# A change to a kernel

A Trainium2 kernel in raw Bass. Each change is traced through the code before it is run; then its result is given, and at the end why.

## The kernel

This version passes the check below. Parts that the changes do not touch are left out, as marked.

~~~python
from contextlib import ExitStack
import numpy as np
import concourse.bass as bass
from concourse import mybir
ALU = mybir.AluOpType
ACT = mybir.ActivationFunctionType
AX = mybir.AxisListType
F32 = mybir.dt.float32
BF16 = mybir.dt.bfloat16
I32 = mybir.dt.int32
U32 = mybir.dt.uint32
F16 = mybir.dt.float16
P = 128
T = 2048
NT = T // P
D = 256
DC = D // P
H = 16
DH = D // H
HG = 4
NG = H // HG
GW = HG * DH
E = 32
INTER = 128
G = 8
EG = E // G
TOPK_G = 4
TOPK = 6
ROUTE_SCALE = 2.5
EPS = 1e-5
SLOT_TILES = T * TOPK // P + E
SLOTS = SLOT_TILES * P
ATTN_SCALE = DH ** -0.5
TERMS = 6
KQ = TERMS * DH
KM = KQ + 3
CH = 512
NCH = T // CH
TPC = CH // P
QT4 = NT // 4
NB = 4
FT = 4
XR = 8
HOT = 4
XW = D + E
AHEAD = 4
TOKENS_FROM, TOKENS_TO = 8, 50
EXPERTS_AT = (1, NCH - 1)
PROJECT_FROM = 146
VW = 32
MASKED = -1e30
SATURATED = 16.6355
GONE = -1e30
SENTINEL = 1e38
PICKED = 2e38
C_QK, C_V, C_G, C_U, C_L = 0, 2 * D, 3 * D, 4 * D, 5 * D
C_END = C_L + E
EARLY, LATE = slice(0, QT4), slice(QT4, NT)
SPLIT = 3
SLOT_TERM = ((0, 0, 1, 1, 0, 2), (0, 1, 0, 1, 2, 0))
COLS = 2 * D // P
STORES = 2 * TERMS * 2
ROUTE_PIECES, SLOT_PIECES = 13, 14
def strips(g, c):
    return [("mx", g, c, t, j, p) for t in range(TPC * c, TPC * c + TPC) for j in range(HG // 2) for p in range(c + 1)]
def projections(tiles):
    order = [("oT", tiles[0])]
    for t in tiles:
        if t + 1 in tiles:
            order.append(("oT", t + 1))
        order.append(("oM", t))
    return order
def due(goals, at):
    upto = 0
    for (a0, n0), (a1, n1) in zip(goals, goals[1:]):
        if at > a0:
            upto = n0 + -(-(n1 - n0) * (min(at, a1) - a0) // (a1 - a0))
    return upto
def whole_order():
    key_blocks = [(g, c, kb) for g in range(NG) for c in range(NCH) for kb in range(TPC * (c + 1))]
    scores, score_goals = [], [(0, 0)]
    for c in range(1, NCH):
        scores += strips(0, c)
        score_goals.append((4 * (key_blocks.index((0, c, 0)) - 1), len(scores)))
    score_goals[-1] = (4 * (key_blocks.index((0, NCH - 1, 0)) - 1), len(scores))
    for g in range(1, NG):
        for c in range(NCH):
            scores += strips(g, c)
        score_goals.append((4 * (key_blocks.index((g, NCH - 1, 0)) - 2), len(scores)))
    tokens = [("tok", u) for u in range(NT // 2)]
    token_goals = [(0, 0), (4 * TOKENS_FROM, 0), (4 * TOKENS_TO, len(tokens))]
    ready = NT - TPC
    ends = projections(range(ready))
    end_goals = [(0, 0), (4 * PROJECT_FROM, 0), (4 * (len(key_blocks) - 1), len(ends))]
    chain = [("route", i) for i in range(ROUTE_PIECES)]
    chain += [("counts",), ("slots", 0), ("ranks",)] + [("slots", i) for i in range(1, 7)]
    chain += [("owner",)] + [("slots", i) for i in range(7, SLOT_PIECES)]
    order = []
    for step in strips(0, 0):
        order += [step, chain.pop(0)]
    opening = len(order)
    order += [("mc", 0, 0), ("mt", 0, 0)]
    fills = [[scores, score_goals, 0], [tokens, token_goals, 0], [ends, end_goals, 0]]
    later = []
    at = 0
    def some(everything=False):
        nonlocal at
        at += 1
        for fill in fills:
            steps, goals, done = fill
            upto = len(steps) if everything else max(done, due(goals, at))
            for step in steps[done:upto]:
                order.append(step)
                if step[0] == "mx" and step == strips(step[1], step[2])[-1]:
                    order.append(("mc", *step[1:3]))
                    later.append((at + 4, ("mt", *step[1:3])))
            fill[2] = upto
        for _ in range(2):
            if chain:
                order.append(chain.pop(0))
        for when, step in [x for x in later if x[0] <= at]:
            order.append(step)
            later.remove((when, step))
    def values(pending):
        order.append(("pv", *pending))
        if pending[2] == TPC * (pending[1] + 1) - 1:
            order.append(("oe", *pending[:2]))
            later.append((at + 4, ("ot", *pending[:2])))
            if pending[1] == NCH - 1:
                order.append(("v4", pending[0] + 1))
    pending = []
    for g, c, kb in key_blocks:
        if (g, c, kb) == (*EXPERTS_AT, 0):
            for block in pending:
                values(block)
            order.append(later.pop()[1])
            pending = []
            before = len(order)
        order.append(("st", g, c, kb, 0))
        some()
        order.append(("st", g, c, kb, 1))
        some()
        if len(pending) == 2:
            values(pending.pop(0))
        order.append(("st", g, c, kb, 2))
        some()
        order.append(("st", g, c, kb, 3))
        some()
        pending.append((g, c, kb))
    some(True)
    assert not later and not chain
    order += [("pv", *block) for block in pending] + [("oe", *pending[-1][:2]), ("ot", *pending[-1][:2])]
    return order[:opening], order[opening:before], order[before:] + projections(range(ready, NT))
def places(order, belongs):
    return {step: n for n, step in enumerate(step for step in order if belongs(step))}
def banks_in_turn(order):
    bank_of, last_in, free, n = {}, {}, [4, 5], 0
    for step in order:
        if step == ("slots", SLOT_PIECES - 1):
            free.insert(0, 7)
        elif for_scalar(step):
            b = free.pop(0)
            free.append(b)
            bank_of[step] = (b, last_in.get(b))
            last_in[b] = n
            n += 1
    return bank_of
def for_scalar(step):
    return step[0] == "st"
def for_vector(step):
    return step[0] in ("mx", "mt", "ot", "oT", "oM", "tok")
def parity(group):
    return group % 2
def layer(nc, x, wqkvT, sw1T, sw3T, gateT, sw2T, woutT, wexp, cos, sin, out):
    xn_dram = nc.dram_tensor("normed_rows", [T, XW], F32, kind="Internal").ap()
    term_rows = nc.dram_tensor("term_rows", [2, H, TERMS, DH, T], BF16, kind="Internal").ap()
    yg_dram = nc.dram_tensor("expert_rows", [SLOTS, D], F32, kind="Internal").ap()
    opening, early, late = whole_order()
    order = opening + early + late
    A_AT, D_AT = places(order, for_scalar), places(order, for_vector)
    A_BANK = banks_in_turn(order)
    PV_AT = places(order, lambda step: step[0] == "pv")
    OE_AT = places(order, lambda step: step[0] == "oe")
    MC_AT = places(order, lambda step: step[0] == "mc")
    with ExitStack() as ctx:
        def sb(name, shape, dt=F32):
            return ctx.enter_context(nc.sbuf_tensor(name, shape, dt))
        def sem(name):
            return ctx.enter_context(nc.semaphore(name))
        d_ring = [ctx.enter_context(nc.psum_tensor(f"vector_banks{i}", [P, 2, 512], F32)) for i in range(2)]
        bank = [d_ring[0][:, 0, :], d_ring[0][:, 1, :], d_ring[1][:, 0, :], d_ring[1][:, 1, :]]
        bank += [ctx.enter_context(nc.psum_tensor(f"bank{i}", [P, 512], F32)) for i in range(4, 8)]
        pv_bank, gu_bank = bank[6], bank[7]
        def carve(region, words):
            at = 0
            def take(shape, dt=F32):
                nonlocal at
# ... lines 198 to 211 left out
        QW = HG * T // 2
        EARLY_WORDS = 15360
        first_words = sb("at_first", [P, EARLY_WORDS])
        at_first = carve(first_words, EARLY_WORDS)
        before = carve(turned[:, 2 * QW:3 * QW], QW)
# ... lines 217 to 221 left out
        res = sb("res", [P, NT, D])
# ... lines 223 to 230 left out
        identb = sb("identb", [P, P], BF16)
# ... lines 232 to 259 left out
        lo_hot = [counting([P, TOPK, P], F16) for b in range(HOT)]
        hi_hot = [counting([P, TOPK, P], F16) for b in range(HOT)]
        row_i = routing([P, P], I32)
        count_from_0 = counting([P, P], F16)
        count_from_1 = counting([P, P], F16)
        token_i = routing([P, NT], I32)
        token = counting([P, NT])
        hi_i = routing([P, NT, TOPK], U32)
        hi = counting([P, NT, TOPK])
        lo1 = counting([P, NT, TOPK])
# ... lines 270 to 276 left out
        ends = sb("ends", [P, E])
# ... lines 278 to 284 left out
        slot_i = sb("slot_i", [P, NT, TOPK], U32)
        tok_i = sb("tok_i", [P, SLOT_TILES], U32)
        slot_w = sb("slot_w", [P, SLOT_TILES])
        tok_sum = sb("tok_sum", [P, SLOT_TILES])
        QK = turned[:, :].bitcast(BF16)
        def q_turned(rows, j, q0, w):
            return QK[rows, j * T + q0:j * T + q0 + w]
        def k_turned(par, rows, j, k0, w):
            at = (1 + par) * HG * T + j * T + k0
            return QK[rows, at:at + w]
        def term_bank(t, kind):
            at = 7 if kind else {NT - 2: 5, NT - 1: 4}.get(t, 0)
            return bank[at][:, 0:SPLIT * P].bitcast(BF16).rearrange("p (n a w) -> p n a w", a=2, w=P)
        V4 = sb("V4", [P, NT, HG, VW])
        more_probs = first_words[:, 0:2 * 2 * CH]
        PT = [half[:, i * 2 * CH:(i + 1) * 2 * CH].rearrange("p (h q) -> p h q", q=CH)
              for half, i in ((probs, 0), (probs, 1), (probs, 2), (probs, 3), (more_probs, 0), (more_probs, 1))]
        mask_q = sb("mask_q", [P, P], BF16)
        mask_k = sb("mask_k", [P, P], BF16)
        mpart = sb("mpart", [P, TPC, HG, NCH])
        mneg = sb("mneg", [P, TPC * HG])
        mrem = sb("mrem", [P, TPC * HG])
        mcat = sb("mcat", [P, TPC * HG, 3], BF16)
        oT = sb("oT", [P, CH])
        rden = sb("rden", [P, TPC, HG])
        wt = xn_all[:, 0:NB * 3, :].rearrange("p (b a) d -> p b (a d)", b=NB)
        wt_flat = xn_all[:, 0:NB * 3, :].rearrange("p a d -> p (a d)")
        xg = ffn([P, XR, XW])
        otT = [ffn([P, DC, P]) for b in range(2)]
        xgT = [ffn_probs([P, DC, P]) for b in range(2)]
        eth = [ffn_probs([P, INTER]) for b in range(2)]
        em = [ffn_probs([P, INTER]) for b in range(2)]
        eh = [ffn_probs([P, INTER]) for b in range(2)]
        ehT = [ffn_probs([P, P]) for b in range(2)]
        ysb = [ffn_probs([P, FT, D]) for b in range(2)]
        names = """x_in w_in tables_in w2_in xn_stored ident_made counts_made
            var_ready root_ready scales_ready xn_ready qk_ready xT_psum xT_ready proj_done rope_done proj_read act_ready hm_ready hT_psum hT_ready
            shared_done shared_added terms_made terms_turned terms_read terms_stored ones_made ones_in
            sig_exp pick_ready counted counts_read ranked ranks_read owner_ready owner_psum owner_row_ready plan_ready slots_ready
            routed weights_stored hot_made tok_ready slot_w_made
            vector_bank_full vector_bank_read scalar_bank_full scalar_bank_read
            v4_ready mcat_ready pv_done o_read
            exp_x_psum exp_x_ready gu_done gate_ready exp_h_ready exp_hT_psum exp_hT_ready y_done y_read weights_in written""".split()
        s = {n: sem(n) for n in names}
        rows_in = [sem(f"rows_in{b}") for b in range(XR)]
        q_in = [sem(f"q_in{c}") for c in range(NCH)]
        k_in = [[sem(f"k_in{b}_{c}") for c in range(NCH)] for b in range(2)]
        y_stored = [sem(f"y_stored{b}") for b in range(2)]
        combined = [sem(f"combined{b}") for b in range(AHEAD)]
        block = ctx.enter_context(nc.Block())
        @block.sync
        def _(sp):
            def load_x(tiles):
                sp.dma_start(res[:, tiles, :], x[tiles.start * P:tiles.stop * P, :].rearrange("(t p) d -> p t d", p=P)
                             ).then_inc(s["x_in"], 16)
# ... lines 340 to 350 left out
            sp.dma_start(QK[KQ:KM, HG * T:2 * HG * T].rearrange("p (a n) -> p a n", n=P),
                         onesb[0:KM - KQ, :].unsqueeze(1).to_broadcast([KM - KQ, HG * T // P, P])).then_inc(s["ones_made"], 16)
            def load_terms(kind, g, c):
                at, arrived = (0, q_in[c]) if kind == 0 else ((1 + parity(g)) * HG * T, k_in[parity(g)][c])
                sp.dma_start(QK[0:KQ, at:at + HG * T].rearrange("p (h q) -> p h q", q=T)[:, :, c * CH:(c + 1) * CH],
                             term_rows[kind, g * HG:(g + 1) * HG, :, :, c * CH:(c + 1) * CH].rearrange("h s d t -> (s d) h t")
                             ).then_inc(arrived, 16)
            def store_weights(quarter):
                sp.wait_ge(s["routed"], quarter + 1)
                rows = xn_dram[quarter * QT4 * P:(quarter + 1) * QT4 * P, :].rearrange("(t p) d -> p t d", p=P)
                sp.dma_start(rows[:, :, D:XW], wgt[:, quarter * QT4:(quarter + 1) * QT4, :]).then_inc(s["weights_stored"], 16)
            def used(g, c):
                sp.wait_ge(s["scalar_bank_full"], A_AT["st", g, c, TPC * (c + 1) - 1, HG - 1] + 1)
            for quarter in range(4):
                sp.wait_ge(s["xn_ready"], QT4 * (quarter + 1))
                rows = xn_dram[quarter * QT4 * P:(quarter + 1) * QT4 * P, :].rearrange("(t p) d -> p t d", p=P)
                sp.dma_start(rows[:, :, 0:D], xn_all[:, quarter * QT4:(quarter + 1) * QT4, :]).then_inc(s["xn_stored"], 16)
                if quarter:
                    store_weights(quarter - 1)
# ... lines 370 to 376 left out
                for kind in range(2):
                    load_terms(kind, 0, quarter)
            def load(e, b, first=False):
                if not first:
                    end = sp.value_load(ends_row[0:1, bass.ds(e - NB, 1)], min_val=1, max_val=SLOT_TILES + 1)
                if not first or b:
                    sp.wait_ge(s["weights_in"], 16 * e)
                if not first:
                    sp.wait_ge(s["y_done"], end)
                    e = sp.snap(e, min_val=0, max_val=E - 1)
                sp.dma_start(wt[:, b, :], wexp[bass.ds(e, 1), :, :].rearrange("e p n -> (e p) n")).then_inc(s["weights_in"], 16)
            sp.wait_ge(s["shared_added"], NT)
            for c in range(NCH):
                load_terms(1, 1, c)
            sp.wait_ge(s["ones_made"], 16)
            sp.dma_start(QK[KQ:KM, 2 * HG * T:3 * HG * T], QK[KQ:KM, HG * T:2 * HG * T]).then_inc(s["ones_in"], 16)
            store_weights(3)
            sp.wait_ge(s["plan_ready"], 1)
            sp.wait_ge(s["xn_stored"], 16 * 4)
            for b in range(NB):
                load(b, b, True)
# ... lines 398 to 413 left out
                used(2, c)
                load_terms(0, 3, c)
            for t in range(NT):
                sp.wait_ge(s["vector_bank_read"], D_AT["oM", t] + 1)
                sp.dma_start(out[t * P:(t + 1) * P, :], res[:, t, :]).then_inc(s["written"], 16)
            sp.wait_ge(s["written"], 16 * NT)
        @block.gpsimd
        def _(gp):
            gp.memset(V4[:, :, :, :], 0.0)
            gp.memset(ident[:, :], 0.0)
            gp.memset(identb[:, :], 0.0)
            gp.memset(mask_q[:, :], 0.0)
            gp.memset(mask_k[:, :], 0.0)
            gp.memset(triu[:, :], 1.0)
            gp.memset(onesb[:, :], 1.0)
            gp.memset(ones_e[:, :], 1.0)
            gp.memset(gx[:, :, G:], SENTINEL)
            gp.memset(ex[:, :, E:], SENTINEL)
            gp.iota(tile_i[:, :], [[0, 1]], base=0, channel_multiplier=P)
            gp.iota(row_i[:, :], [[1, P]], base=0, channel_multiplier=0)
            gp.iota(token_i[:, :], [[P, NT]], base=0, channel_multiplier=1)
            gp.drain()
            gp.tensor_copy(count_from_0[:, :], row_i[:, :])
            gp.tensor_copy(token[:, :], token_i[:, :])
            gp.drain()
            gp.tensor_scalar(count_from_1[:, :], count_from_0[:, :], 1.0, None, ALU.add)
            gp.drain()
            gp.memset(V4[:, :, :, DH:DH + 1], 1.0)
            for m in (ident, identb):
                gp.affine_select(out=m[:, :], in_=m[:, :], compare_op=ALU.not_equal, fill=1.0, base=0,
                                 pattern=[[-1, P]], channel_multiplier=1)
            gp.affine_select(out=mask_q[:, :], in_=mask_q[:, :], compare_op=ALU.is_ge, fill=MASKED, base=0,
                             pattern=[[-1, P]], channel_multiplier=1)
            gp.affine_select(out=mask_k[:, :], in_=mask_k[:, :], compare_op=ALU.is_ge, fill=MASKED, base=0,
                             pattern=[[1, P]], channel_multiplier=-1)
            gp.affine_select(out=triu[:, :], in_=triu[:, :], compare_op=ALU.is_gt, fill=0.0, base=0,
                             pattern=[[1, P]], channel_multiplier=-1)
            gp.tensor_copy(tile_at[:, :], tile_i[:, :]).then_inc(s["ident_made"], 1)
            def split_terms(t, b):
                gp.wait_ge(s["qk_ready"], t + 1)
                if t >= 2:
                    gp.wait_ge(s["terms_turned"], 2 * (t - 1))
                gp.tensor_copy(split[b][:, 0, :], qk[b][:, :])
                gp.drain()
                gp.tensor_tensor(left[:, :], qk[b][:, :], split[b][:, 0, :], ALU.subtract)
                gp.drain()
                gp.tensor_copy(split[b][:, 1, :], left[:, :])
                gp.drain()
                gp.tensor_tensor(split[b][:, 2, :], left[:, :], split[b][:, 1, :], ALU.subtract).then_inc(s["terms_made"], 1)
                gp.drain()
            def gated_up(t, b):
                gp.wait_ge(s["hm_ready"], t + 1)
                if t >= 2:
                    gp.wait_ge(s["hT_psum"], t - 1)
                gp.tensor_tensor(hb[b][:, :], hm[b][:, :], u1[b][:, :], ALU.mult).then_inc(s["act_ready"], 1)
                gp.drain()
            for t in range(NT - 1):
                split_terms(t, t % 2)
                gated_up(t, t % 2)
            gated_up(NT - 1, (NT - 1) % 2)
            split_terms(NT - 1, (NT - 1) % 2)
            gp.wait_ge(s["slots_ready"], 1)
            for t in range(NT):
                if t >= HOT:
                    gp.wait_ge(s["vector_bank_full"], D_AT["tok", (t - HOT) // 2] + 1)
                for j in range(TOPK):
                    gp.tensor_scalar(lo_hot[t % HOT][:, j, :], count_from_1[:, :], lo1[:, t, j:j + 1], None, ALU.is_equal)
                    last = gp.tensor_scalar(hi_hot[t % HOT][:, j, :], count_from_0[:, :], hi[:, t, j:j + 1],
                                            token[:, t:t + 1], ALU.is_equal, ALU.mult)
                last.then_inc(s["hot_made"], 1)
            gp.wait_ge(s["xn_stored"], 16 * 4)
            gp.wait_ge(s["weights_stored"], 16 * 4)
            gp.wait_ge(s["tok_ready"], 1)
            gp.wait_ge(s["plan_ready"], 1)
            def take_weights(n):
                e = gp.value_load(owner_row[0:1, n:n + 1], min_val=0, max_val=E - 1)
                gp.wait_ge(rows_in[n % XR], 16 * (n // XR + 1))
                gp.tensor_copy(slot_w[:, n:n + 1], xg[:, n % XR, bass.ds(D + e, 1)]).then_inc(s["slot_w_made"], 1)
            for n in range(SLOT_TILES):
                if n >= XR:
                    gp.wait_ge(s["exp_x_psum"], n - XR + 1)
                    gp.wait_ge(s["slot_w_made"], n - XR + 1)
                gp.indirect_dma_start(xg[:, n % XR, :], None, xn_dram,
                                      bass.IndirectOffsetOnAxis(ap=tok_i[:, n:n + 1], axis=0)).then_inc(rows_in[n % XR], 16)
                if n >= 3:
                    take_weights(n - 3)
            for n in range(SLOT_TILES - 3, SLOT_TILES):
                take_weights(n)
            for h in range(2):
                gp.wait_ge(y_stored[h], 16 * (SLOT_TILES // (2 * FT)))
            gp.wait_ge(s["shared_added"], NT)
            def combine(tiles):
                for j in range(TOPK):
                    for t in tiles:
                        if t >= AHEAD or j:
                            gp.wait_ge(combined[t % AHEAD], 16 * (TOPK * (t // AHEAD) + j))
                        gp.indirect_dma_start(res[:, t, :], None, yg_dram,
                                              bass.IndirectOffsetOnAxis(ap=slot_i[:, t, j:j + 1], axis=0),
                                              compute_op=ALU.add).then_inc(combined[t % AHEAD], 16)
            for tiles in range(0, NT, AHEAD):
                combine(range(tiles, tiles + AHEAD))
        @block.scalar
        def _(act):
            A = nc.scalar.activation
            def copy(dst, src):
                return A(dst, src, ACT.Copy)
            def norm(t):
                A(xn_all[:, t, :], res[:, t, :], ACT.Identity, bias=shift[:, t:t + 1], scale=rstd[:, t:t + 1]
                  ).then_inc(s["xn_ready"], 1)
            def row_turned(t, b, early=False):
                act.wait_ge(s["xT_psum"], t + 1)
                if not early:
                    act.wait_ge(s["proj_done"], t - 1)
                copy(xT[b][:, :, :], bank[0][:, 0:D].rearrange("p (c n) -> p c n", n=P)).then_inc(s["xT_ready"], 1)
            def proj_read(t, b, early=False):
                act.wait_ge(s["proj_done"], t + 1)
                if not early:
                    act.wait_ge(s["act_ready"], t - 1)
                A(th[b][:, :], bank[3 + b][:, D:2 * D], ACT.Tanh, scale=0.5)
                A(g1[b][:, :], bank[3 + b][:, D:2 * D], ACT.Copy, scale=0.5)
                copy(v_all[:, bass.ds(t, 1), :].rearrange("p a n -> p (a n)"), bank[3 + b][:, 0:D])
                copy(u1[b][:, :], bank[5][:, 0:D])
                copy(logit[:, bass.ds(t, 1), :].rearrange("p a n -> p (a n)"), bank[5][:, D:D + E]).then_inc(s["proj_read"], 1)
            def hidden_turned(t, b, early=False):
                act.wait_ge(s["hT_psum"], t + 1)
                if not early:
                    act.wait_ge(s["shared_done"], t - 1)
                copy(hT[b][:, :, :], bank[7][:, 0:D].rearrange("p (c n) -> p c n", n=P)).then_inc(s["hT_ready"], 1)
            def terms_turned(t, kind):
                act.wait_ge(s["terms_turned"], 2 * t + (1 if kind else 2))
                if t >= 2 * QT4:
                    act.wait_ge(s["terms_stored"], 16 * STORES * (t // QT4 - 1))
                copy(staged[t // QT4 % 2][:, :, 2 * kind:2 * kind + 2, t % QT4 * P:(t % QT4 + 1) * P],
                     term_bank(t, kind)).then_inc(s["terms_read"], 1)
            def gate_exp(quarter):
                act.drain()
                A(sig[:, bass.ds(QT4 * quarter, QT4), :], logit[:, bass.ds(QT4 * quarter, QT4), :], ACT.Exp,
                  scale=-1.0).then_inc(s["sig_exp"], 1)
# ... lines 552 to 580 left out
            def take_v(group):
                copy(V4[:, :, :, 0:DH], v_all[:, :, group * GW:(group + 1) * GW].rearrange("p t (h d) -> p t h d", d=DH)
                     ).then_inc(s["v4_ready"], 1)
            def attend(steps, pvs, score_steps):
                for step in steps:
                    n = A_AT.get(step)
                    if step[0] == "pv":
                        pvs += 1
                    elif step[0] == "oe":
                        _, g, c = step
                        act.wait_ge(s["pv_done"], pvs)
                        before_it = [x for x in OE_AT if OE_AT[x] == OE_AT[step] - 1]
                        if before_it:
                            act.wait_ge(s["vector_bank_full"], D_AT["ot", before_it[0][1], before_it[0][2]] + 1)
                        copy(oT[:, :], pv_bank[:, :]).then_inc(s["o_read"], 1)
                    elif step[0] == "st":
                        _, g, c, kb, h = step
                        width = min(CH, CH - (kb - TPC * c) * P)
                        v = score_steps
                        score_steps += 1
                        act.wait_ge(s["scalar_bank_full"], n + 1)
                        if pvs >= 2:
                            act.wait_ge(s["pv_done"], pvs - (h >= 2))
                        A(PT[v // 2 % 6][:, v % 2, 0:width], bank[A_BANK[step][0]][:, 0:width], ACT.Exp).then_inc(s["scalar_bank_read"], 1)
                    elif step[0] == "v4":
                        act.wait_ge(s["pv_done"], pvs)
                        take_v(step[1])
                return pvs, score_steps
            take_v(0)
            pvs, score_steps = attend(early, 0, 0)
            def gate(n):
                act.wait_ge(s["gu_done"], n + 1)
                if n >= 2:
                    act.wait_ge(s["exp_h_ready"], n - 1)
                A(eth[n % 2][:, :], bank[2 + n % 2][:, 0:INTER], ACT.Tanh, scale=0.5).then_inc(s["gate_ready"], 1)
            def turn(n):
                act.wait_ge(s["exp_hT_psum"], n + 1)
                if n >= 2:
                    act.wait_ge(s["y_done"], n)
                copy(ehT[n % 2][:, :], bank[4 + n % 2][:, 0:P]).then_inc(s["exp_hT_ready"], 1)
            def keep_y(n):
                h = n // FT % 2
                act.wait_ge(s["y_done"], n + 2)
                if n % FT == 0 and n >= 2 * FT:
                    act.wait_ge(y_stored[h], 16 * (n // (2 * FT)))
                copy(ysb[h][:, n % FT, :], bank[6 + n % 2][:, 0:D]).then_inc(s["y_read"], 1)
                if n % FT == FT - 1:
                    act.wait_ge(s["y_read"], n + 1)
                    act.dma_start(yg_dram[(n - FT + 1) * P:(n + 1) * P, :].rearrange("(a p) d -> p a d", p=P),
                                  ysb[h][:, :, :]).then_inc(y_stored[h], 16)
# ... lines 631 to 641 left out
        def _(dve):
            V = nc.vector
            def rope(t, b):
# ... lines 645 to 648 left out
                def heads(a):
                    return a.rearrange("p (c h d) -> p c h d", c=2, d=DH)
# ... lines 651 to 657 left out
                dve.drain()
                V.tensor_tensor(qk[b][:, :], rope_c[:, :], rope_s[:, :], ALU.add).then_inc(s["qk_ready"], 1)
            def shared_act(t, b, early):
                dve.wait_ge(s["proj_read"], t + 1)
                if not early:
                    dve.wait_ge(s["act_ready"], t - 1)
                V.scalar_tensor_tensor(out=hm[b][:, :], in0=th[b][:, :], scalar=1.0, in1=g1[b][:, :],
                                       op0=ALU.add, op1=ALU.mult).then_inc(s["hm_ready"], 1)
                dve.drain()
            def shared_add(t):
                dve.wait_ge(s["shared_done"], t + 1)
                row = res[:, bass.ds(t, 1), :].rearrange("p a n -> p (a n)")
                V.tensor_tensor(row, row, bank[6][:, 0:D], ALU.add).then_inc(s["shared_added"], 1)
            def statistics(tiles, part):
                dve.wait_ge(s["x_in"], 16 * part)
# ... lines 673 to 677 left out
                dve.drain()
                V.tensor_scalar(var[:, tiles], mv[:, tiles, 1], EPS, None, ALU.add).then_inc(s["var_ready"], 1)
                dve.wait_ge(s["root_ready"], part)
                V.reciprocal(rstd[:, tiles], root[:, tiles])
# ... lines 682 to 690 left out
                V.scalar_tensor_tensor(out=shift[:, tiles], in0=mv[:, tiles, 0], scalar=-1.0, in1=rstd[:, tiles],
                                       op0=ALU.mult, op1=ALU.mult).then_inc(s["scales_ready"], 1)
            def route(quarter):
                tiles = slice(QT4 * quarter, QT4 * (quarter + 1))
# ... lines 695 to 810 left out
                V.tensor_scalar(ends_row[0:1, :], ends[0:1, :], 1.0 / P, 1.0, ALU.mult, ALU.add).then_inc(s["plan_ready"], 1)
            slot_steps = find_slots()
            def attend(steps):
                for step in steps:
# ... lines 815 to 826 left out
                    elif step[0] == "mc":
# ... lines 828 to 837 left out
                        dve.drain()
                        V.tensor_tensor(mcat[:, :, 2], mrem[:, :], mcat[:, :, 1], ALU.subtract).then_inc(s["mcat_ready"], 1)
                    elif step[0] == "mt":
                        _, g, c = step
                        dve.wait_ge(s["vector_bank_full"], n + 1)
                        V.tensor_copy(QK[KQ:KM, 0:HG * T].rearrange("p (h q) -> p h q", q=T)[:, :, c * CH:(c + 1) * CH],
                                      ring[KQ:KM, :, :].rearrange("p a b -> p (a b)").bitcast(BF16).rearrange("p (h q) -> p h q", q=CH)
                                      ).then_inc(s["vector_bank_read"], 1)
                    elif step[0] == "oT":
                        t = step[1]
                        dve.wait_ge(s["vector_bank_full"], n + 1)
                        V.tensor_copy(otT[t % 2][:, :, :], ring[:, 0, 0:D].rearrange("p (c n) -> p c n", n=P)
                                      ).then_inc(s["vector_bank_read"], 1)
                    elif step[0] == "oM":
                        t = step[1]
                        dve.wait_ge(s["vector_bank_full"], n + 1)
                        dve.wait_ge(combined[t % TPC], 16 * TOPK * (t // TPC + 1))
                        V.tensor_tensor(res[:, t, :], res[:, t, :], ring[:, 0, 0:D], ALU.add).then_inc(s["vector_bank_read"], 1)
                    elif step[0] == "ot":
                        _, g, c = step
                        dve.wait_ge(s["vector_bank_full"], n + 1)
                        o4 = ring[:, 0, :].rearrange("p (t h v) -> p t h v", t=TPC, h=HG)
                        V.reciprocal(rden[:, :, :], o4[:, :, :, DH])
                        dve.drain()
                        V.tensor_tensor(o_all[:, TPC * c:TPC * (c + 1), g * GW:(g + 1) * GW].rearrange("p t (h d) -> p t h d", d=DH),
                                        o4[:, :, :, 0:DH], rden[:, :, :].unsqueeze(3).to_broadcast([P, TPC, HG, DH]),
                                        ALU.mult).then_inc(s["vector_bank_read"], 1)
                    elif step[0] == "tok":
                        u = step[1]
                        dve.wait_ge(s["vector_bank_full"], n + 1)
                        dve.drain()
                        if u == 0:
                            V.tensor_copy(tok_sum[:, :], ring[:, 0, 0:SLOT_TILES]).then_inc(s["vector_bank_read"], 1)
                        else:
                            V.tensor_tensor(tok_sum[:, :], tok_sum[:, :], ring[:, 0, 0:SLOT_TILES], ALU.add).then_inc(s["vector_bank_read"], 1)
                        if u == NT // 2 - 1:
                            dve.drain()
                            V.tensor_copy(tok_i[:, :], tok_sum[:, :]).then_inc(s["tok_ready"], 1)
            attend(opening)
            shared_add(NT - 1)
            attend(early)
            assert next(routing_steps, "over") == "over" and next(slot_steps, "over") == "over"
            def rows(n):
                dve.wait_ge(s["exp_x_psum"], n + 1)
                if n >= 2:
                    dve.wait_ge(s["gu_done"], n - 1)
                V.tensor_copy(xgT[n % 2][:, :, :], bank[n % 2][:, 0:D].rearrange("p (c n) -> p c n", n=P)).then_inc(s["exp_x_ready"], 1)
            def gated(n):
                dve.wait_ge(s["gate_ready"], n + 1)
                if n >= 2:
                    dve.wait_ge(s["exp_hT_psum"], n - 1)
                V.scalar_tensor_tensor(out=em[n % 2][:, :], in0=eth[n % 2][:, :], scalar=1.0, in1=bank[2 + n % 2][:, 0:INTER],
                                       op0=ALU.add, op1=ALU.mult)
                dve.wait_ge(s["slot_w_made"], n + 1)
                dve.drain()
                V.scalar_tensor_tensor(out=eh[n % 2][:, :], in0=em[n % 2][:, :], scalar=slot_w[:, n:n + 1],
                                       in1=bank[2 + n % 2][:, INTER:2 * INTER],
                                       op0=ALU.mult, op1=ALU.mult).then_inc(s["exp_h_ready"], 1)
            for n in range(SLOT_TILES + 1):
                if n < SLOT_TILES:
# ... lines 898 to 902 left out
        def _(pe):
            mm = nc.tensor.matmul
            def turn(dst, src, eye):
                return nc.tensor.transpose(dst, src, eye)
            def turn_row(t, first=False):
                pe.wait_ge(s["xn_ready"], t + 1)
                if not first:
                    pe.wait_ge(s["xT_ready"], t)
                for c in range(DC):
                    last = turn(bank[0][:, c * P:(c + 1) * P], xn_all[:, t, c * P:(c + 1) * P], ident[:, :])
                last.then_inc(s["xT_psum"], 1)
            def proj(t, b, first=False, early=False):
                pe.wait_ge(s["xT_ready"], t + 1)
                if not early:
# ... lines 917 to 925 left out
                last.then_inc(s["proj_done"], 1)
            def turn_hidden(t, b, first=False):
                pe.wait_ge(s["act_ready"], t + 1)
                if not first:
                    pe.wait_ge(s["hT_ready"], t)
                for c in range(DC):
                    last = turn(bank[7][:, c * P:(c + 1) * P], hb[b][:, c * P:(c + 1) * P], ident[:, :])
                last.then_inc(s["hT_psum"], 1)
            def shared_down(t, b, first=False):
                pe.wait_ge(s["hT_ready"], t + 1)
                if not first:
                    pe.wait_ge(s["shared_added"], t)
                for c in range(DC):
                    last = mm(bank[6][:, 0:D], hT[b][:, c, :], sw2[:, c, :], start=c == 0, stop=c == DC - 1)
                last.then_inc(s["shared_done"], 1)
# ... lines 941 to 974 left out
            def weights(k):
                if k not in expert_of:
                    expert_of[k] = pe.value_load(owner_row[0:1, k:k + 1])
                return expert_of[k]
            def attend(steps):
                for step in steps:
# ... lines 981 to 1007 left out
                    elif step[0] == "mt":
                        _, g, c = step
                        pe.wait_ge(s["mcat_ready"], MC_AT["mc", g, c] + 1)
                        for j in range(HG):
                            for t in range(TPC):
                                k = j % 2 * TPC + t
                                last = turn(ring[KQ:KM, j // 2, :].bitcast(BF16)[:, k * P:(k + 1) * P],
                                            mcat[:, t * HG + j, :], identb[:, :])
                        last.then_inc(full, 1)
                    elif step[0] == "st":
                        _, g, c, kb, h = step
                        off = max(0, kb - TPC * c) * P
                        if kb == 0 and h == 0:
                            pe.wait_ge(s["vector_bank_read"], D_AT["mt", g, c] + 1)
                            if c == 0 and g == 0:
                                pe.wait_ge(s["ones_made"], 16)
                            if c == 0 and g == 1:
                                pe.wait_ge(s["ones_in"], 16)
                        diag = kb >= TPC * c
                        last = mm(ring[:, 0:CH - off], k_turned(parity(g), slice(0, KM), h, kb * P, P),
                                  q_turned(slice(0, KM), h, c * CH + off, CH - off), start=True, stop=not diag)
                        if diag:
                            last = mm(ring[:, 0:P], identb[:, :], mask_k[:, :], start=False, stop=True)
                        last.then_inc(full, 1)
                    elif step[0] == "pv":
                        _, g, c, kb = step
                        off = max(0, kb - TPC * c) * P
                        v = PV_AT[step]
                        if kb == 0 and c == 0:
                            pe.wait_ge(s["v4_ready"], g + 1)
                        if v == 0:
                            pe.wait_ge(s["shared_added"], NT)
                        if kb == 0 and v:
                            pe.wait_ge(s["o_read"], OE_AT["oe", g, c])
                        pe.wait_ge(s["scalar_bank_read"], A_AT["st", g, c, kb, HG - 1] + 1)
                        for h in range(HG):
                            last = mm(pv_bank[VW * h:VW * (h + 1), off:CH], V4[:, kb, h, :],
                                      PT[(2 * v + h // 2) % 6][:, h % 2, 0:CH - off],
                                      start=kb == 0, stop=kb == TPC * (c + 1) - 1, skip_group_check=True)
                        last.then_inc(s["pv_done"], 1)
                    elif step[0] == "ot":
                        _, g, c = step
                        pe.wait_ge(s["o_read"], OE_AT["oe", g, c] + 1)
                        for t in range(TPC):
                            last = turn(ring[:, 0, t * P:(t + 1) * P], oT[:, t * P:(t + 1) * P], ident[:, :])
                        last.then_inc(full, 1)
                    elif step[0] == "oT":
                        t = step[1]
                        pe.wait_ge(s["vector_bank_read"], D_AT["ot", NG - 1, t // TPC] + 1)
                        for c in range(DC):
                            last = turn(ring[:, 0, c * P:(c + 1) * P], o_all[:, t, c * P:(c + 1) * P], ident[:, :])
                        last.then_inc(full, 1)
                    elif step[0] == "oM":
                        t = step[1]
                        pe.wait_ge(s["vector_bank_read"], D_AT["oT", t] + 1)
                        for c in range(DC):
                            last = mm(ring[:, 0, 0:D], otT[t % 2][:, c, :], wout[:, c, :], start=c == 0, stop=c == DC - 1)
                        last.then_inc(full, 1)
                    elif step[0] == "tok":
                        u = step[1]
                        for t in (2 * u, 2 * u + 1):
                            pe.wait_ge(s["hot_made"], t + 1)
                            for j in range(TOPK):
                                last = mm(ring[:, 0, 0:SLOT_TILES], lo_hot[t % HOT][:, j, :], hi_hot[t % HOT][:, j, :],
# ... lines 1072 to 1087 left out
                    elif step[0] == "owner":
                        pe.wait_ge(s["ranks_read"], 1)
                        pe.wait_ge(s["owner_ready"], 1)
                        mm(gu_bank[0:1, 256:256 + P], owner[:, 0:1], ident[:, :], start=True, stop=True).then_inc(s["owner_psum"], 1)
            pe.wait_ge(s["rope_done"], NT)
            pe.wait_ge(s["proj_read"], NT)
# ... lines 1094 to 1099 left out
            attend(early)
            pe.wait_ge(s["vector_bank_read"], 1 + max(D_AT[step] for step in early if step in D_AT))
            pe.wait_ge(s["scalar_bank_read"], 1 + max(A_AT[step] for step in early if step in A_AT))
            pe.wait_ge(s["o_read"], 1 + max(OE_AT[step] for step in early if step in OE_AT))
            pe.wait_ge(s["tok_ready"], 1)
            pe.wait_ge(s["plan_ready"], 1)
            def rows(n):
                pe.wait_ge(rows_in[n % XR], 16 * (n // XR + 1))
                for c in range(DC):
                    last = turn(bank[n % 2][:, c * P:(c + 1) * P], xg[:, n % XR, c * P:(c + 1) * P], ident[:, :])
                last.then_inc(s["exp_x_psum"], 1)
            def gate_up(n):
                e = weights(n)
                pe.wait_ge(s["exp_x_ready"], n + 1)
                pe.wait_ge(s["weights_in"], (e & (E - 1)) * 16 + 16)
                at = e % NB * (3 * D)
                for c in range(DC):
                    last = mm(bank[2 + n % 2][:, 0:2 * INTER], xgT[n % 2][:, c, :], wt_flat[:, bass.ds(at + c * D, D)],
                              start=c == 0, stop=c == DC - 1)
                last.then_inc(s["gu_done"], 1)
            def hidden(n):
                pe.wait_ge(s["exp_h_ready"], n + 1)
                turn(bank[4 + n % 2][:, 0:P], eh[n % 2][:, :], ident[:, :]).then_inc(s["exp_hT_psum"], 1)
            def down(n):
                at = weights(n) % NB * (3 * D)
                pe.wait_ge(s["exp_hT_ready"], n + 1)
                if n >= 2:
                    pe.wait_ge(s["y_read"], n - 1)
                mm(bank[6 + n % 2][:, 0:D], ehT[n % 2][:, :], wt_flat[:, bass.ds(at + 2 * D, D)],
                   start=True, stop=True).then_inc(s["y_done"], 1)
            pe.sem_inc(s["y_done"], 1)
            for n in range(SLOT_TILES + 3):
# ... lines 1132 to 1141 left out
def rope_tables():
    inv = (np.float32(1.0) / np.float32(10000.0) ** (np.arange(0, DH, 2, dtype=np.float32) / np.float32(DH))).astype(np.float32)
    ang = np.outer(np.arange(T, dtype=np.float32), inv).astype(np.float32)
    ang = np.concatenate([ang, ang], axis=1).astype(np.float64)
    sign = np.where(np.arange(DH) % 2 == 0, -1.0, 1.0)
    c, n = np.cos(ang), np.sin(ang) * sign
    return (np.concatenate([c * ATTN_SCALE, c], 1).astype(np.float32),
            np.concatenate([n * ATTN_SCALE, n], 1).astype(np.float32))
def kernel(L0_attn_x, L0_attn_Wqkv, L0_attn_Wout, L0_ffn_gate_w, L0_ffn_w11, L0_ffn_w33, L0_ffn_w22,
# ... lines 1151 to 1153 left out
    def lay(a):
        return np.ascontiguousarray(a)
# ... lines 1156 to 1171 left out
    args = [nc.dram_tensor(n, a.shape, mybir.dt.from_np(a.dtype), kind="ExternalInput").ap() for n, a in arrays.items()]
    out = nc.dram_tensor("out", [T, D], F32, kind="ExternalOutput").ap()
# ... lines 1174 to 1177 left out
~~~

## The check

Each version is built for the chip and then run in the instruction-level simulator with its race detector on. The run must end, and the outputs must be finite and agree with the reference within bounds. A version can fail by a data race, a semaphore race, a deadlock, NaN or inf, wrong values, a read of memory that it has not written, or a refusal by the build. The simulator fills memory that was never written with NaN and refuses most reads of bytes that still belong to an earlier tile. The race detector takes semaphore waits and drains, with what follows from them, as order. Queue order serves between TensorE's matmuls and transposes, except in the row-tile case below; on another engine it does not order a compute instruction's write after an earlier compute instruction's read, whatever the distance. It also counts as data races, when nothing orders them, two engines on one PSUM bank and 32-partition quadrant, reads included; two matmuls from different row tiles of one tiling mode into one bank and quadrant; and two Pool instructions in which different Q7 cores both read or both write the same 16 partitions, the cores being counted from each operand's start partition. A wait on an engine's compute instruction covers its earlier compute instructions. Most reads of SBUF or PSUM bytes last written under another tensor's name are refused, padding included.

## Change 1, to the kernel above

~~~diff
--- before.py
+++ after.py
@@ -44,7 +44,10 @@
 HOT = 4
 XW = D + E
 AHEAD = 4
-TOKENS_FROM, TOKENS_TO = 8, 50
+TOKENS_FROM, TOKENS_TO = 11, 57
+HOT_FROM, HOT_TO = 1, 46
+ROWS_FROM, ROWS_TO = 57, 62
+SUMS_FROM, SUMS_TO = 66, 136
 EXPERTS_AT = (1, NCH - 1)
 PROJECT_FROM = 146
 VW = 32
@@ -92,6 +95,12 @@
     ready = NT - TPC
     ends = projections(range(ready))
     end_goals = [(0, 0), (4 * PROJECT_FROM, 0), (4 * (len(key_blocks) - 1), len(ends))]
+    hots = [("hot", t, j) for t in range(NT) for j in range(TOPK)]
+    hot_goals = [(0, 0), (4 * HOT_FROM, 0), (4 * HOT_TO, len(hots))]
+    first_rows = [("rows", n) for n in range(XR)]
+    row_goals = [(0, 0), (4 * ROWS_FROM, 0), (4 * ROWS_TO, XR)]
+    sums = [("sum", t, j) for t4 in range(0, NT, AHEAD) for j in range(TOPK) for t in range(t4, t4 + AHEAD)]
+    sum_goals = [(0, 0), (4 * SUMS_FROM, 0), (4 * SUMS_TO, len(sums))]
     chain = [("route", i) for i in range(ROUTE_PIECES)]
     chain += [("counts",), ("slots", 0), ("ranks",)] + [("slots", i) for i in range(1, 7)]
     chain += [("owner",)] + [("slots", i) for i in range(7, SLOT_PIECES)]
@@ -100,7 +109,8 @@
         order += [step, chain.pop(0)]
     opening = len(order)
     order += [("mc", 0, 0), ("mt", 0, 0)]
-    fills = [[scores, score_goals, 0], [tokens, token_goals, 0], [ends, end_goals, 0]]
+    fills = [[scores, score_goals, 0], [tokens, token_goals, 0], [ends, end_goals, 0],
+             [hots, hot_goals, 0], [first_rows, row_goals, 0], [sums, sum_goals, 0]]
     later = []
     at = 0
     def some(everything=False):
@@ -139,12 +149,16 @@
         order.append(("st", g, c, kb, 0))
         some()
         order.append(("st", g, c, kb, 1))
+        if kb >= TPC * c:
+            order.append(("mk", g, c, kb, 0))
         some()
         if len(pending) == 2:
             values(pending.pop(0))
         order.append(("st", g, c, kb, 2))
         some()
         order.append(("st", g, c, kb, 3))
+        if kb >= TPC * c:
+            order.append(("mk", g, c, kb, 1))
         some()
         pending.append((g, c, kb))
     some(True)
@@ -182,6 +196,7 @@
     PV_AT = places(order, lambda step: step[0] == "pv")
     OE_AT = places(order, lambda step: step[0] == "oe")
     MC_AT = places(order, lambda step: step[0] == "mc")
+    MK_AT = places(order, lambda step: step[0] == "mk")
     with ExitStack() as ctx:
         def sb(name, shape, dt=F32):
             return ctx.enter_context(nc.sbuf_tensor(name, shape, dt))
@@ -300,7 +315,6 @@
         PT = [half[:, i * 2 * CH:(i + 1) * 2 * CH].rearrange("p (h q) -> p h q", q=CH)
               for half, i in ((probs, 0), (probs, 1), (probs, 2), (probs, 3), (more_probs, 0), (more_probs, 1))]
         mask_q = sb("mask_q", [P, P], BF16)
-        mask_k = sb("mask_k", [P, P], BF16)
         mpart = sb("mpart", [P, TPC, HG, NCH])
         mneg = sb("mneg", [P, TPC * HG])
         mrem = sb("mrem", [P, TPC * HG])
@@ -323,7 +337,7 @@
             sig_exp pick_ready counted counts_read ranked ranks_read owner_ready owner_psum owner_row_ready plan_ready slots_ready
             routed weights_stored hot_made tok_ready slot_w_made
             vector_bank_full vector_bank_read scalar_bank_full scalar_bank_read
-            v4_ready mcat_ready pv_done o_read
+            masked v4_ready mcat_ready pv_done o_read
             exp_x_psum exp_x_ready gu_done gate_ready exp_h_ready exp_hT_psum exp_hT_ready y_done y_read weights_in written""".split()
         s = {n: sem(n) for n in names}
         rows_in = [sem(f"rows_in{b}") for b in range(XR)]
@@ -423,7 +437,6 @@
             gp.memset(ident[:, :], 0.0)
             gp.memset(identb[:, :], 0.0)
             gp.memset(mask_q[:, :], 0.0)
-            gp.memset(mask_k[:, :], 0.0)
             gp.memset(triu[:, :], 1.0)
             gp.memset(onesb[:, :], 1.0)
             gp.memset(ones_e[:, :], 1.0)
@@ -444,8 +457,6 @@
                                  pattern=[[-1, P]], channel_multiplier=1)
             gp.affine_select(out=mask_q[:, :], in_=mask_q[:, :], compare_op=ALU.is_ge, fill=MASKED, base=0,
                              pattern=[[-1, P]], channel_multiplier=1)
-            gp.affine_select(out=mask_k[:, :], in_=mask_k[:, :], compare_op=ALU.is_ge, fill=MASKED, base=0,
-                             pattern=[[1, P]], channel_multiplier=-1)
             gp.affine_select(out=triu[:, :], in_=triu[:, :], compare_op=ALU.is_gt, fill=0.0, base=0,
                              pattern=[[1, P]], channel_multiplier=-1)
             gp.tensor_copy(tile_at[:, :], tile_i[:, :]).then_inc(s["ident_made"], 1)
@@ -472,19 +483,44 @@
                 gated_up(t, t % 2)
             gated_up(NT - 1, (NT - 1) % 2)
             split_terms(NT - 1, (NT - 1) % 2)
-            gp.wait_ge(s["slots_ready"], 1)
-            for t in range(NT):
-                if t >= HOT:
-                    gp.wait_ge(s["vector_bank_full"], D_AT["tok", (t - HOT) // 2] + 1)
-                for j in range(TOPK):
-                    gp.tensor_scalar(lo_hot[t % HOT][:, j, :], count_from_1[:, :], lo1[:, t, j:j + 1], None, ALU.is_equal)
-                    last = gp.tensor_scalar(hi_hot[t % HOT][:, j, :], count_from_0[:, :], hi[:, t, j:j + 1],
-                                            token[:, t:t + 1], ALU.is_equal, ALU.mult)
-                last.then_inc(s["hot_made"], 1)
-            gp.wait_ge(s["xn_stored"], 16 * 4)
-            gp.wait_ge(s["weights_stored"], 16 * 4)
-            gp.wait_ge(s["tok_ready"], 1)
-            gp.wait_ge(s["plan_ready"], 1)
+            def fetch_rows(n):
+                gp.indirect_dma_start(xg[:, n % XR, :], None, xn_dram,
+                                      bass.IndirectOffsetOnAxis(ap=tok_i[:, n:n + 1], axis=0)).then_inc(rows_in[n % XR], 16)
+            def attend(steps):
+                for step in steps:
+                    if step[0] == "hot":
+                        _, t, j = step
+                        if t == 0 and j == 0:
+                            gp.wait_ge(s["slots_ready"], 1)
+                        if t >= HOT and j == 0:
+                            gp.wait_ge(s["vector_bank_full"], D_AT["tok", (t - HOT) // 2] + 1)
+                        gp.tensor_scalar(lo_hot[t % HOT][:, j, :], count_from_1[:, :], lo1[:, t, j:j + 1], None, ALU.is_equal)
+                        last = gp.tensor_scalar(hi_hot[t % HOT][:, j, :], count_from_0[:, :], hi[:, t, j:j + 1],
+                                                token[:, t:t + 1], ALU.is_equal, ALU.mult)
+                        if j == TOPK - 1:
+                            last.then_inc(s["hot_made"], 1)
+                    elif step[0] == "mk":
+                        _, g, c, kb, j = step
+                        gp.wait_ge(s["scalar_bank_read"], A_AT["st", g, c, kb, 2 * j + 1] + 1)
+                        tile = PT[(2 * PV_AT["pv", g, c, kb] + j) % 6][:, :, 0:P]
+                        gp.affine_select(out=tile, in_=tile, compare_op=ALU.is_ge, fill=0.0, base=0,
+                                         pattern=[[0, 2], [1, P]], channel_multiplier=-1).then_inc(s["masked"], 1)
+                    elif step[0] == "rows":
+                        n = step[1]
+                        if n == 0:
+                            gp.wait_ge(s["xn_stored"], 16 * 4)
+                            gp.wait_ge(s["weights_stored"], 16 * 4)
+                            gp.wait_ge(s["tok_ready"], 1)
+                            gp.wait_ge(s["plan_ready"], 1)
+                        fetch_rows(n)
+                    elif step[0] == "sum":
+                        _, t, j = step
+                        if t >= AHEAD or j:
+                            gp.wait_ge(combined[t % AHEAD], 16 * (TOPK * (t // AHEAD) + j))
+                        gp.indirect_dma_start(res[:, t, :], None, yg_dram,
+                                              bass.IndirectOffsetOnAxis(ap=slot_i[:, t, j:j + 1], axis=0),
+                                              compute_op=ALU.add).then_inc(combined[t % AHEAD], 16)
+            attend(early)
             def take_weights(n):
                 e = gp.value_load(owner_row[0:1, n:n + 1], min_val=0, max_val=E - 1)
                 gp.wait_ge(rows_in[n % XR], 16 * (n // XR + 1))
@@ -493,8 +529,7 @@
                 if n >= XR:
                     gp.wait_ge(s["exp_x_psum"], n - XR + 1)
                     gp.wait_ge(s["slot_w_made"], n - XR + 1)
-                gp.indirect_dma_start(xg[:, n % XR, :], None, xn_dram,
-                                      bass.IndirectOffsetOnAxis(ap=tok_i[:, n:n + 1], axis=0)).then_inc(rows_in[n % XR], 16)
+                    fetch_rows(n)
                 if n >= 3:
                     take_weights(n - 3)
             for n in range(SLOT_TILES - 3, SLOT_TILES):
@@ -502,16 +537,7 @@
             for h in range(2):
                 gp.wait_ge(y_stored[h], 16 * (SLOT_TILES // (2 * FT)))
             gp.wait_ge(s["shared_added"], NT)
-            def combine(tiles):
-                for j in range(TOPK):
-                    for t in tiles:
-                        if t >= AHEAD or j:
-                            gp.wait_ge(combined[t % AHEAD], 16 * (TOPK * (t // AHEAD) + j))
-                        gp.indirect_dma_start(res[:, t, :], None, yg_dram,
-                                              bass.IndirectOffsetOnAxis(ap=slot_i[:, t, j:j + 1], axis=0),
-                                              compute_op=ALU.add).then_inc(combined[t % AHEAD], 16)
-            for tiles in range(0, NT, AHEAD):
-                combine(range(tiles, tiles + AHEAD))
+            attend(late)
         @block.scalar
         def _(act):
             A = nc.scalar.activation
@@ -1023,11 +1049,8 @@
                                 pe.wait_ge(s["ones_made"], 16)
                             if c == 0 and g == 1:
                                 pe.wait_ge(s["ones_in"], 16)
-                        diag = kb >= TPC * c
                         last = mm(ring[:, 0:CH - off], k_turned(parity(g), slice(0, KM), h, kb * P, P),
-                                  q_turned(slice(0, KM), h, c * CH + off, CH - off), start=True, stop=not diag)
-                        if diag:
-                            last = mm(ring[:, 0:P], identb[:, :], mask_k[:, :], start=False, stop=True)
+                                  q_turned(slice(0, KM), h, c * CH + off, CH - off), start=True, stop=True)
                         last.then_inc(full, 1)
                     elif step[0] == "pv":
                         _, g, c, kb = step
@@ -1040,6 +1063,8 @@
                         if kb == 0 and v:
                             pe.wait_ge(s["o_read"], OE_AT["oe", g, c])
                         pe.wait_ge(s["scalar_bank_read"], A_AT["st", g, c, kb, HG - 1] + 1)
+                        if kb >= TPC * c:
+                            pe.wait_ge(s["masked"], MK_AT["mk", g, c, kb, 1] + 1)
                         for h in range(HG):
                             last = mm(pv_bank[VW * h:VW * (h + 1), off:CH], V4[:, kb, h, :],
                                       PT[(2 * v + h // 2) % 6][:, h % 2, 0:CH - off],
~~~

### Trace

1. Hunks in order.
 - Constants: `TOKENS_FROM, TOKENS_TO` become 11, 57; windows for hot, rows and sums are added.
 - `whole_order`: three new fills, plus `("mk", g, c, kb, 0/1)` after the second and fourth `st` of each diagonal block.
 - `MK_AT` numbers the `mk` steps.
 - `mask_k` loses its tensor, memset and select. Semaphore `masked` is added.
 - Pool: the one-hot loop, the first XR gathers and the combine move into `attend(early)` and `attend(late)`, and `mk` does an `affine_select` on a `PT` tile.
 - PE: the mask matmul goes, `stop=True` is set, and `pv` waits for `masked`.

2. Where do the steps fall? Each group has 4+8+12+16 = 40 key blocks, so `EXPERTS_AT` (1, 3) is block 64, `at` 256. Hot spans `at` 4..184, tokens 44..228, rows 228..248, all in `early`. Sums span 264..544, all in `late`. Pool's `attend(late)` follows the `y_stored` and `shared_added` waits, so no sum precedes its rows.

3. Does `mk` touch the right tile? ACT writes `PT[v // 2 % 6][:, v % 2, 0:width]` with `v` counting `st` steps: block n, head h gives half 2n + h//2. PE reads `(2 * v + h // 2) % 6` with v = n, and `mk` uses `(2 * PV_AT + j) % 6`. Block 0 uses halves 0 and 1, block 2 halves 4 and 5, block 3 halves 0 and 1 again. Block 64 gives 128 % 6 = 2, the same for `mk` and `pv`. The late ACT call is left out, but PE's formula, which it must match, is untouched.

4. Is the mask right? Keys lie on partitions and queries in columns starting at `c * CH + off`, with off = (kb - TPC*c)*128, so column i and partition p are the same token when i = p. `pattern=[[0, 2], [1, P]]`, multiplier -1 and `is_ge` keep i - p >= 0 for both heads and put 0 elsewhere. The old `mask_k` had the same pattern. Columns past 128 are later queries and need none. For kb - TPC*c = 3 the width is 128, so `0:P` stays inside what ACT wrote. The fill of 0 equals exp(-1e30).

5. May exp of an unmasked future key overflow? The shift is the row maximum from the `mx` strips under `mask_q`, so a future score may exceed it. Overflow needs an excess of about 88. Scores come from normalised rows with `ATTN_SCALE` 0.25. The weights' size is not printed, so this cannot be closed by number; ordinary scores stay far below that. An inf here would be replaced by the select, though it could be reported on the way. This remains the one numeric risk.

6. Order of accesses to `PT`. ACT write to Pool: `mk` j waits for `scalar_bank_read` at head 2j+1, which covers head 2j as well. Pool to PE: `pv` waits for `masked` at `MK_AT[..., 1] + 1`, and the j = 0 mask is earlier on Pool. Completion on the increment means the write has landed in SBUF, as the Trainium skill's GPSIMD Engine Reference says.

7. Pool to the next ACT write: block 3, head 0 rewrites half 0. There `pvs` is 1, so the `if pvs >= 2` wait is skipped. Is that open? ACT waits for `scalar_bank_full` of `st` block 3 head 0. PE issues `pv` 0 between `st` 1 and `st` 2 of block 2, so that matmul is after `pv` 0, which waited for block 0's masks. TensorE matmuls complete in program order by the skill's TensorE page. For block n >= 4, `pv_done >= n-2` at heads 0 and 1 and `n-1-1` at heads 2 and 3 cover `pv` n-3. Both close.

8. The expert stage reuses `probs` through `ffn_probs`. DVE's `xgT` write waits for `exp_x_psum`, raised by PE after every early `pv`, each behind its masks. ACT's `eth` follows `gu_done`. In `late`, `mk` waits for ACT's new write. Ordered.

9. Deadlock at the start: `hot` (0, 0) falls at `at` 5 (ceil(96*1/180) = 1) and waits for `slots_ready`. The chain has 13+1+1+1+6+1+7 = 30 pieces, 8 go in the opening, and the other 22 take 11 calls, so the last is at `at` 11. Does anything up to there need a Pool step behind that hot? Block 0's two `mk` precede `at` 5. The only `pv` before `at` 11 is `pv` 0, which needs `masked` >= 2: given. `pv` 1 comes in block 3, after `at` 14. PE's `owner` is chain index 22, at `at` 8. ACT's exps of blocks 1 and 2 wait for no Pool work (`pvs` below 2). The exact incrementing line in find_slots is left out, but its pieces all end by `at` 11. No cycle.

10. Hot against tok. Tok u appears at `at` 45 + 23u: 45, 68, 91, 114, 137, 160, 183, 206. Tile t's first hot appears past 4 + 11.25t: t=4 at 50, t=6 at 72, t=8 at 95, t=10 at 117, t=12 at 140, t=14 at 162. Each waits for tok (t-4)//2: 45, 68, 91, 114, 137, 160, always earlier. In reverse, tok u needs tile 2u+1 complete, past 24.6 + 22.5u: 25 for u=0, 183 for u=7 against 206. Always earlier. Apart from the wait for `slots_ready` in step 9, the other waits of Pool and PE also look backwards in one order, so no cycle forms.

11. One-hot reuse: the wait at j == 0 covers all six writes of the tile, and `hot_made` rises on the sixth, so PE's `t + 1` is unchanged. Tok 7 reads the regions until `at` 206, later than before. The carve bodies are partly left out. The printed followers, `xg` and `otT`, are written only after `tok_ready`, which follows the last tok.

12. Rows: n = 0 keeps all four waits, and tok 7 at 206 precedes `at` 229. The eight gathers run in `early` before PE's `rows_in` waits. For n >= XR both old waits stand, with `fetch_rows` inside the `if`; n < XR is fetched once only. `rows_in` counts 16*(n//XR+1) still match.

13. Sums: order is t4, j, t, as in the old combine; t=0, j=1 waits 16, and t=4, j=0 waits 96 on `combined[0]`. Total per semaphore is 384. DVE's `oM` waits for 96*(t//4+1), and ends start at 584 against the last sum by 544. An `mk` behind a sum waits only for DMA completions. Closed.

14. Legality: `PT` is SBUF, so Pool may touch it; all partitions start at 0, so each core keeps its own 16. `masked` reaches 128. Other engines' attend heads are partly left out; the printed branches test `step[0]`, and the new names match none. `mask_k` has no other printed reader. `stop=True` on the single score matmul closes its group.

15. Weighing: nothing found fails. The riskiest new access is Pool's in-place select on `PT` between ACT and PE, closed by `pe.wait_ge(s["masked"], MK_AT["mk", g, c, kb, 1] + 1)` and, for reuse, by `scalar_bank_full` and `pv_done`. Left over are the size of unmasked scores and unseen region bodies. The forecast is a pass.

Verdict before the run: it passes the check (chance of passing: 83 in 100).

### Result

The version passed the check. It also gave the right result on a Trainium2 chip.

## Why change 1 passed

A near version deadlocked:

~~~text
DeadlockException: Deadlock detected!
simulate(): machine quiescent with 31 timeline(s) still parked — deadlock:
  core 0 I-11380: parked on SemWait { wait: SyncWait { sync_type: semaphore, id: 142, ant_name: Some("hot_made"), wait_mode: sem_ge_imm, wait_value: Some(4), wait_reg: None }, receive_overhead_ns: 29 }
  core 0 I-212: parked on SemWait { wait: SyncWait { sync_type: semaphore, id: 147, ant_name: Some("scalar_bank_full"), wait_mode: sem_ge_imm, wait_value: Some(48), wait_reg: None }, receive_overhead_ns: 0 }
[cut]
~~~

From that version to this one:

~~~diff
--- before.py
+++ after.py
@@ -45,5 +45,5 @@
 XW = D + E
 AHEAD = 4
-TOKENS_FROM, TOKENS_TO = 5, 51
+TOKENS_FROM, TOKENS_TO = 11, 57
 HOT_FROM, HOT_TO = 1, 46
 ROWS_FROM, ROWS_TO = 57, 62
~~~

PE, ACT, DVE and Pool walk one `order`, so waits that look only at steps placed earlier cannot close a cycle among them. The pair that decides here is `tok`, where PE waits `pe.wait_ge(s["hot_made"], t + 1)`, and `hot`, which now shares Pool's queue with `mk`. `TOKENS_FROM, TOKENS_TO = 11, 57` keeps this: `("tok", 1)` falls at `at` 68, while tile 3's last hot falls at 48.

With `5, 51`, `("tok", 1)` falls at 44, four calls before that hot. Block 11 is diagonal, so both its `mk` steps stand on Pool before the last hot. The first of them waits for `scalar_bank_read` of 46, which needs the `st` steps that PE has behind `tok` 1. PE waits for Pool, Pool for ACT, and ACT for PE.

The message fits. The wait for `hot_made` 4 is tile 3 in `tok` 1. The wait for `scalar_bank_full` 48 has the value of `used(0, 1)`, whose call on the sync queue would be in left-out lines. It is likely a bystander: it needs block 11's last `st`, while ACT itself would stop at 45, since PE has issued 44 `st` steps before `tok` 1. The message names neither engine, and the rest is cut, but the code leaves Pool one place to stop: PE's wait for `hot_made` 3 has passed, and between the last hots of tiles 2 and 3 Pool waits only in `mk` steps, of which only block 11's need `st` steps behind `tok` 1. The rule comes from the code's own waits and in-order queues.

The trace in hindsight. Step 10 decided it: it compared `tok` and `hot` places in both directions. Its numbers recount: tok at 45, 68 to 206, and tile 2u+1 complete at 25, 48 to 183. It listed only the first and last of the reverse direction; the middle ones hold too, since the gap grows from 20 to 23. 

Step 9 also recounts (30 chain pieces, the last at `at` 11), but rested partly on left-out `find_slots` lines; step 11 rested on left-out `carve` bodies, and step 5 guessed the size of unmasked scores. The result settles these for the check's inputs: no deadlock, no overlap and no inf was reported. Step 5's overflow with other inputs is not run.

To carry over. When work is moved into a shared step order, place each producer and consumer by number for every trip and require the producer first, or check, as in step 9, that nothing the producer needs stands behind the consumer, above all when a new step on the producer's queue waits for work that the consumer's queue issues later.
